# A change to a kernel

A Trainium2 kernel in raw Bass. Each change is traced through the code before it is run; then its result is given, and at the end why.

## The inputs

From the reference program:

~~~python
kernel_name = 'mk_adaln_ffn_d4_seqx_r8_6ba9fa'
~~~

The reference program's inputs, by name, type and shape:

~~~text
x: float32 [64, 32, 128]
cond_8: float32 [64, 8]
L0_cond_weight: float32 [8, 128, 128]
L0_cond_mask: float32 [128, 128]
L0_cond_bias: float32 [128]
L0_ffn_Wg: float32 [8, 128]
L0_ffn_ln_scale: float32 [8, 128]
L0_ffn_ln_bias: float32 [8, 128]
L0_ffn_W1: float32 [8, 128, 32]
L0_ffn_b1: float32 [8, 32]
L0_ffn_W2: float32 [8, 32, 128]
L0_ffn_b2: float32 [8, 128]
L1_cond_skill_gate: float32 [8, 128, 512]
L1_cond_skill_up: float32 [8, 128, 512]
L1_cond_skill_down: float32 [8, 512, 128]
L1_cond_shared_gate: float32 [128, 512]
L1_cond_shared_up: float32 [128, 512]
L1_cond_shared_down: float32 [512, 128]
L1_ffn_gate_w: float32 [128, 32]
L1_ffn_shared_gate_w: float32 [128, 256]
L1_ffn_shared_up_w: float32 [128, 256]
L1_ffn_shared_down_w: float32 [256, 128]
L1_ffn_routed_gate_w: float32 [32, 128, 256]
L1_ffn_routed_up_w: float32 [32, 128, 256]
L1_ffn_routed_down_w: float32 [32, 256, 128]
L2_cond_W_base: float32 [128, 128]
L2_cond_b_base: float32 [128]
L2_cond_As: float32 [8, 16, 128]
L2_cond_Bs: float32 [8, 128, 16]
L2_ffn_weight: float32 [128, 128]
L2_ffn_ln_gamma: float32 [128]
L2_ffn_ln_beta: float32 [128]
L3_cond_W_up: float32 [8, 256, 128]
L3_cond_b_up: float32 [8, 256]
L3_cond_W_gate: float32 [8, 256, 128]
L3_cond_b_gate: float32 [8, 256]
L3_cond_W_down: float32 [8, 128, 256]
L3_cond_b_down: float32 [8, 128]
L3_ffn_k0: bool [256, 512]
L3_ffn_k1: bool [512, 512]
L3_ffn_k2: bool [512, 128]
L3_ffn_s0: float32 []
L3_ffn_s1: float32 []
L3_ffn_s2: float32 []
~~~

## The kernel

This version passes the check below. Parts that the changes do not touch are left out, as marked.

~~~python
from contextlib import ExitStack
import numpy as np
import concourse.bass as bass
from concourse import mybir
F32 = mybir.dt.float32
F32R = mybir.dt.float32r
BF16 = mybir.dt.bfloat16
I32 = mybir.dt.int32
U8 = mybir.dt.uint8
ALU = mybir.AluOpType
ENGINE = mybir.EngineType
ACT = mybir.ActivationFunctionType
AX_X = mybir.AxisListType.X
P = 128
NSEQ, SEQ = 64, 32
NTOK = NSEQ * SEQ
NT = NTOK // P
SPT = P // SEQ
CH = 512
NC = NTOK // CH
TPC = CH // P
E = 8
H0 = 32
I1 = 512
EF, IF = 32, 256
I3 = 256
R2 = 16
# ... lines 28 to 32 left out
GF = NT + EF - 1
# ... lines 34 to 40 left out
B1, BF = I1 // P, IF // P
EARLY = NC // 2
UNIT_G1 = NC * B1
UNIT_FS = UNIT_G1 + G1
UNIT_FR = UNIT_FS + EARLY * BF
UNIT_FT = UNIT_FR + GF
# ... lines 47 to 93 left out
        self.sem, self.n = sem, 0
# ... lines 95 to 105 left out
def at_least(e, sem, value):
    if value > 0:
        e.wait_ge(sem, value)
def bc(ap, n):
    return ap.unsqueeze(2).broadcast_to([ap.shape[0], ap.shape[1], n])
def bm(ap, m):
    return ap.unsqueeze(1).broadcast_to([ap.shape[0], m, ap.shape[1]])
def split(ap, m):
    return ap.rearrange("p (m n) -> p m n", m=m)
# ... lines 115 to 118 left out
def block(b):
    return slice(b * P, (b + 1) * P)
def chunk(c):
    return slice(c * CH, (c + 1) * CH)
def run(chain):
    for _ in chain:
# ... lines 125 to 133 left out
    core = Core()
    core.nc, core.ctx, core.A, core.out = nc, ctx, A, out
    core.where32, core.where16 = where32, where16
    core.S = Signals(nc, ctx)
    memory(core)
    return core
def memory(core):
# ... lines 141 to 146 left out
    def put(name, shape, dt=F32, at=top):
        tensor = nc.alloc_sbuf_tensor_at(name, shape, dt, offset=at[0])
        at[0] += -(-int(np.prod(shape[1:])) * size_of[dt] // 32) * 32
        return tensor
    core.cst = put("cst", [P, sum(n for _, n in core.where32.values())])
    core.csb = put("csb", [P, sum(n for _, n in core.where16.values())], BF16)
    core.xT = put("xT", [P, NTOK])
    core.mixT = put("mixT", [P, NTOK + 2 * P])
    core.small = put("small", [P, 2048])
    core.scratch = put("scratch", [P, 1088])
    core.ints = put("ints", [P, 1024], I32)
    core.hotb1 = put("hotb1", [P, E], BF16)
    core.hotb3 = put("hotb3", [P, E], BF16)
    core.at1 = put("at1", [P, SPT * G1], BF16)
    core.at3 = put("at3", [P, SPT * G3], BF16)
    core.xg = put("xg", [P, RINGX, P])
    core.gated = put("gated", [P, 2, I1])
    core.hid = put("hid", [P, 3, I1])
    core.compared = put("compared", [P, NT * EF])
    core.hotF = put("hotF", [P, NT * EF], BF16)
    core.upto = put("upto", [P, (2 + EF) * NT], BF16)
    core.shared1 = put("shared1", [P, W1C])
    core.sharedF = put("sharedF", [P, W1F])
# ... lines 170 to 176 stand in the diff
    core.s3 = put("s3", [P, 3])
    core.w3 = put("w3", [P, RING3, W3C])
    ring, feed = top[0], top[0] + RING1 * W1C * 4
    core.w1 = put("w1", [P, RING1, W1C])
    core.wf = put("wf", [P, RINGF, W1F], at=[ring])
    core.bhi = put("bhi", [P, 2, 4 * CH], F32R, at=[ring])
    core.blo = put("blo", [P, 2, 4 * CH], F32R, at=[ring + 8 * CH * 4])
    assert max(16 * CH * 4, RINGF * W1F * 4) <= RING1 * W1C * 4
    at = [feed]
    core.l0w = put("l0w", [P, (E + 1) * P], at=at)
    core.maskT = core.l0w[:, E * P:]
    core.cond_all = put("cond_all", [P, E * NSEQ], at=at)
    core.scaled = put("scaled", [P, 2, E, CH], at=at)
    core.l0p = put("l0p", [P, L0P], at=at)
    core.w10, core.w20 = core.l0p[:, 0:E * H0], split(core.l0p[:, E * H0:E * H0 + 2 * P], 2)
    core.lnsT, core.wg0, core.b10, core.l0b = (core.l0p[:, L0P - b:L0P - a] for a, b in (
        (E + 3, 3 * E + 3), (3, E + 3), (1, 3), (0, 1)))
    core.b10s = put("b10s", [P, 2], at=at)
    core.w10s = put("w10s", [P, E * H0], at=at)
    core.w10b = put("w10b", [P, E * H0], at=at)
    core.b20 = put("b20", [E, 3 * P], at=at)
    core.b20p = put("b20p", [E, 3 * P], BF16, at=at)
    core.oh0 = put("oh0", [P, NT * E], BF16, at=at)
    core.ohT = put("ohT", [E, NTOK], BF16, at=at)
    core.gated0 = put("gated0", [P, 2, CH], at=at)
    core.h0 = put("h0", [P, 2, 2, CH], at=at)
    core.yT = put("yT", [P, NTOK], at=at)
    core.xhat = put("xhat", [P, NT, P], at=at)
    assert at[0] <= end, (at[0], end)
    at = [feed]
    core.mix_rows = put("mix_rows", [P, NT, P], at=at)
    core.sorted_rows = put("sorted_rows", [P, NT, P], at=at)
    core.sortedT = put("sortedT", [P, NTOK], at=at)
    core.routed = put("routed", [P, NTOK], at=at)
    there = [at[0]]
    core.lanes_hot = put("lanes_hot", [P, NT, P], BF16, at=there)
    core.tiles_hot = put("tiles_hot", [P, NT, 2 * NT], BF16, at=there)
    core.rows2 = put("rows2", [P, NT, P], at=at)
    assert there[0] <= at[0]
    core.xn = put("xn", [P, NTOK], at=at)
# ... lines 217 to 222 stand in the diff
    assert at[0] <= end, (at[0], end)
    at = [feed]
    core.ahi = put("ahi", [P, 2, 4 * CH], F32R, at=at)
    core.alo = put("alo", [P, 2, 4 * CH], F32R, at=at)
    core.uhi = put("uhi", [P, NTOK], F32R, at=at)
    core.ulo = put("ulo", [P, NTOK], F32R, at=at)
    core.uT = core.mixT
    core.x_out = split(core.mixT[:, 0:NTOK], NT)
    core.bank = [core.ctx.enter_context(nc.psum_tensor(f"bank{i}", [P, CH], F32)) for i in range(8)]
    core.small_at = core.ints_at = 0
    def dram(name, n):
        return nc.dram_tensor(name, [n, P], F32).ap()
    core.mix_dram = dram("mix_dram", NTOK)
    core.routed_dram = dram("routed_dram", NTOK)
    small_tiles(core)
def c32(core, name, rows=P):
    at, n = core.where32[name]
    return core.cst[0:rows, at:at + n]
def c16(core, name, rows=P):
    at, n = core.where16[name]
    return core.csb[0:rows, at:at + n]
def some(core, n):
    core.small_at += n
    assert core.small_at <= core.small.shape[1], core.small_at
    return core.small[:, core.small_at - n:core.small_at]
# ... lines 248 to 252 left out
def small_tiles(core):
    core.cond2, core.condT, core.gate_w, core.halves = some(core, E), some(core, NSEQ), some(core, EF), some(core, NT)
    core.minus1, core.ex, core.warm = some(core, 1), some(core, E), some(core, 1)
    core.wpair, core.hpair, core.hfirst = some(core, 1), some(core, E), some(core, E)
    core.wones, core.atf = core.scratch[:, 0:P], core.scratch[:, P:P + SPT * G1]
    core.route1, core.route3 = Core(), Core()
    for r, groups in ((core.route1, G1), (core.route3, G3)):
# ... lines 260 to 262 left out
        r.upto, r.place = some(core, E), some(core, 1)
        r.src, r.dst, r.first = some_ints(core, SPT * groups), some_ints(core, SPT * groups), some_ints(core, groups)
    core.scale1 = some(core, SPT * G1)
    core.var = [some(core, TPC) for _ in range(2 * NC)]
    core.rstd = [some(core, TPC) for _ in range(2 * NC)]
    core.stats0, core.best0, core.stats2 = some(core, 6 * NT), some(core, NT), some(core, 6 * NT)
# ... lines 269 to 275 stand in the diff
    core.last_scale = some(core, 1)
def entries(core, engine, table, first, n, most):
    return core.nc.values_load_multi_w_load_instructions(
        table[0:1, first:first + n], engines=(engine,), min_val=0, max_val=most,
# ... lines 280 to 288 left out
def sync_program(core, e):
    A, S = core.A, core.S
    e.dma_start(core.xT[:, chunk(0)], A["xT"][:, chunk(0)]).then_inc(S["got_xT0"], 16)
    e.dma_start(core.cond_all[:, :], A["cond_all"].partition_broadcast(P)).then_inc(S["got_cond_all"], 16)
    e.dma_start(core.cond2[0:NSEQ, :], A["cond"]).then_inc(S["got_cond"], 16)
    e.dma_start(core.cond2[NSEQ:P, :], A["cond"]).then_inc(S["got_cond"], 16)
    e.dma_start(core.xT[:, chunk(2)], A["xT"][:, chunk(2)]).then_inc(S["got_xT2"], 16)
# ... lines 296 to 302 stand in the diff
    e.dma_start(core.sharedF[:, :], A["w1f"][0]).then_inc(S["got_sharedF"], 16)
    e.wait_ge(S["route_first"], 1)
    for g in range(G1):
        if g >= RING1:
            e.wait_ge(S["down"], UNIT_G1 + g - RING1 + 1)
        row, = entries(core, ENGINE.SP, core.route1.first, g, 1, E * P)
        e.dma_start(core.w1[:, g % RING1, :], rows_of(A["w1c"])[bass.ds(row, P), :]).then_inc(S[f"got_w1_{g % RING1}"], 16)
        if g == RING1:
            e.wait_ge(S["x1"], NC)
            for name, at, n in (("k0", 0, 2 * F3), ("k1", 2 * F3, 4 * F3), ("k2", 6 * F3, 4 * P)):
                e.dma_start(core.kraw[:, at:at + n], A[name]).then_inc(S["got_k"], 16)
# ... lines 314 to 316 left out
    for c in range(NC):
        e.wait_ge(S["mix_rows"], c + 1)
        e.dma_start(tiles_of(core.mix_dram[c * CH:(c + 1) * CH]), core.mix_rows[:, c * TPC:(c + 1) * TPC, :]).then_inc(S["kept_mix"], 16)
    e.wait_ge(S["firstF"], 1)
    e.wait_ge(S["down"], UNIT_FS)
    for p in range(GF):
# ... lines 323 to 327 left out
        e.dma_start(core.wf[:, p % RINGF, :], rows_of(A["w1f"])[bass.ds(row, P), :]).then_inc(pair_ring(core, p)[0], 16)
    e.wait_ge(S["unsorted"], 16 * NT)
    e.wait_ge(S["sourceF"], 1)
    for c in range(NC):
        e.dma_start(core.rows2[:, c * TPC:(c + 1) * TPC, :], tiles_of(core.routed_dram[c * CH:(c + 1) * CH])).then_inc(S[f"back_{c}"], 16)
# ... lines 333 to 335 left out
    for c in range(NC):
        e.wait_ge(S["turned4"], c + 1)
        e.dma_start(tiles_of(core.out)[:, c * TPC:(c + 1) * TPC, :], core.x_out[:, c * TPC:(c + 1) * TPC, :]).then_inc(S["stored"], 16)
    e.wait_ge(S["stored"], 16 * NC)
def sync_third(core, e, i):
    row, = entries(core, ENGINE.SP, core.route3.first, i, 1, (E - 1) * P)
    e.dma_start(core.w3[:, i % RING3, :], rows_of(core.A["w3c"])[bass.ds(row, P), :]).then_inc(core.S[f"got_w3_{i % RING3}"], 16)
def gpsimd_program(core, e):
    S = core.S
    e.memset(core.halves, -0.5).then_inc(S["halves"], 1)
    e.wait_ge(S["got_l0p"], 16)
    e.tensor_tensor(split(core.w10s[:, :], E), split(core.w10, E), bc(core.lnsT[:, 0:E], H0), ALU.mult).then_inc(S["w10s"], 1)
    e.tensor_tensor(split(core.w10b[:, :], E), split(core.w10, E), bc(core.lnsT[:, E:2 * E], H0), ALU.mult).then_inc(S["w10b"], 1)
# ... lines 349 to 357 left out
    e.memset(core.routed[:, :], 0.0).then_inc(S["routed_zero"], 1)
# ... lines 359 to 364 left out
    for t in range(NT):
        e.wait_ge(S["sink"], SINK_FR + t + EF)
        e.indirect_dma_start(core.routed_dram, bass.IndirectOffsetOnAxis(core.sourceF[:, t:t + 1], 0),
                             core.routed[:, block(t)], None).then_inc(S["unsorted"], 16)
# ... lines 369 to 375 left out
def gpsimd_power(core, e, n):
    e.wait_ge(core.S["var"], n + 1)
    e.tensor_tensor(core.rstd[n], core.var[n], core.halves[:, 0:TPC], ALU.pow).then_inc(core.S["rstd"], 1)
def gpsimd_columns(core, e, r, g):
    for s, at in enumerate(entries(core, ENGINE.Pool, r.src, SPT * g, SPT, NTOK - SEQ)):
        made = e.tensor_copy(core.xg[:, g % RINGX, s * SEQ:(s + 1) * SEQ], core.xT[:, bass.ds(at, SEQ)])
# ... lines 382 to 390 left out
def transposes(core, e, k, of):
    for t in range(TPC):
        last = e.transpose(core.bank[k][:, block(t)], of(t), c32(core, "ident"))
    return last
def tensor_maps(core, e):
    S, bank = core.S, core.bank
# ... lines 397 to 409 left out
def tensor_routing(core, e):
    S, b = core.S, core.bank[7]
    for _ in range(13):
        yield
    for nth, r in ((1, core.route1), (2, core.route3)):
        W = SPT * r.groups
# ... lines 416 to 424 left out
        e.matmul(b[:, E:2 * E], c16(core, "ones"), r.hotb[:, :], start=True, stop=True).then_inc(S["route_ranks"], 1)
# ... lines 426 to 429 left out
        made = e.matmul(b[0:1, 160:160 + W], c16(core, "ones")[:, 0:1], r.at[:, :], start=True, stop=True)
# ... lines 431 to 441 left out
    e.matmul(b[:, NSEQ:NSEQ + 1], c32(core, "ones"), core.absw, start=True, stop=True).then_inc(S["prepared2"], 1)
def tensor_layer0(core, e, c):
    S, bank = core.S, core.bank
    i = c % 2
    b0, b1, b2, b3 = (4 * i + k for k in range(4))
# ... lines 447 to 460 left out
        made = e.matmul(bank[b2][:, t * E:(t + 1) * E], core.yT[:, tile[t]], core.wg0, start=True, stop=True)
    made.then_inc(S["logits0"], 1)
    at_least(e, S["x1"], c - 1)
    transposes(core, e, b1, lambda t: core.yT[:, tile[t]]).then_inc(S["y_turned"], 1)
# ... lines 465 to 472 left out
        made = e.transpose(half[:, block(t)], core.oh0[:, j * E:(j + 1) * E], c16(core, "ident"))
# ... lines 474 to 479 left out
    transposes(core, e, b3, lambda t: core.xhat[:, c * TPC + t, :]).then_inc(S["xhat_turned"], 1)
    yield
    for h, k, k2 in ((0, b0, b2), (1, b3, b1)):
# ... lines 483 to 490 left out
        e.matmul(bank[k][:, :], core.w10s[:, block(h)], core.yT[:, chunk(c)], start=True, stop=True).then_inc(S["up0"], 1)
# ... lines 492 to 497 left out
    to = bank[b1][:, :]
# ... lines 499 to 501 left out
        made = e.matmul(to, core.b20p[:, block(n)], core.ohT[:, chunk(c)], start=False, stop=n == 2)
    made.then_inc(S["out0"], 1)
def tensor_first(core, e, n, w, width, xT, wide):
    S, bank = core.S, core.bank
# ... lines 506 to 513 left out
        made = e.matmul(bank[u][:, at + b * P:at + (b + 1) * P], w[:, width + b * P:width + (b + 1) * P], xT, start=True, stop=True)
    made.then_inc(S["gu"], 1)
def tensor_first_shared(core, e, n, w, b, width, xT):
    S, bank = core.S, core.bank
    e.matmul(bank[n % 2][:, :], w[:, block(b)], xT, start=True, stop=True)
    e.matmul(bank[2 + n % 2][:, :], w[:, width + b * P:width + (b + 1) * P], xT, start=True, stop=True).then_inc(S["gu"], 1)
def tensor_mixture1(core, e):
    S, bank = core.S, core.bank
# ... lines 522 to 537 left out
    def second_products(n):
        e.wait_ge(S["hid"], n + 1)
# ... lines 540 to 565 left out
def tensor_ffn1(core, e):
    S, bank = core.S, core.bank
    def shared_first(n, c, b):
        e.wait_ge(S["hid"], n - 1)
# ... lines 570 to 572 left out
    def shared_second(n, s, b):
        if b == 0:
            e.wait_ge(S["sink"], s - 1)
        e.wait_ge(S["hid"], n + 1)
        e.matmul(bank[4 + s % 2][:, :], core.sharedF[:, 2 * IF + b * P:2 * IF + (b + 1) * P], core.hid[:, n % 3, :],
                 start=b == 0, stop=b == BF - 1).then_inc(S["down"], 1)
    core.tensor_shared_first, core.tensor_shared_second = shared_first, shared_second
# ... lines 580 to 584 left out
    def turn_mixture(c):
        if c == 0:
            e.wait_ge(S["prepared2_read"], 1)
        at_least(e, S["mix_rows"], c)
        transposes(core, e, 7, lambda t: core.mixT[:, block(c * TPC + t)]).then_inc(S["mix_turned"], 1)
    e.wait_ge(S["sink"], SINK_FS)
    for j in range(NT):
        made = e.matmul(split(bank[6][:, :], EF)[:, :, j], core.mixT[:, block(j)], core.gate_w, start=True, stop=True)
    made.then_inc(S["logitsF"], 1)
    first_products(0)
    turn_mixture(0)
    first_products(1)
    e.wait_ge(S["uptoF"], 1)
    for k in range(3):
        e.matmul(bank[5][0:EF, k:k + 1], split(core.upto[:, (2 - k) * NT:(2 - k + EF) * NT], EF)[:, :, NT - 1],
                 c16(core, "ones")[:, 0:1], start=True, stop=True)
    e.matmul(bank[6][:, :], c16(core, "not_before"), core.hotF[:, :], start=True, stop=False)
# ... lines 602 to 609 stand in the diff
            e.wait_ge(S["lanes_hot"], 1 + j // (NT // 2))
        made = e.matmul(bank[6][:, 0:2 * NT], core.lanes_hot[:, j, :], core.tiles_hot[:, j, :], start=j == 0, stop=j == NT - 1)
    made.then_inc(S["sourced"], 1)
    e.wait_ge(S["ofpair"], 1)
    for k in range(3):
        made = e.matmul(bank[5][:, 64 * (k + 1):64 * (k + 1) + GF], core.ofpair[:, block(k - 1)] if k else c32(core, "ones", EF),
# ... lines 616 to 622 left out
    def turn(t):
# ... lines 624 to 629 left out
        e.transpose(bank[6 + t % 2][:, 0:P], core.sorted_rows[:, t, :], c32(core, "ident")).then_inc(S["sorted_turned"], 1)
    def first_pair(p):
        n = UNIT_FR + p
        got, earlier = pair_ring(core, p)
        e.wait_ge(got, 16 * (earlier + p // RINGF + 1))
        e.wait_ge(S["hid"], n - 1 if p < 2 else n - 3)
# ... lines 636 to 638 left out
    def second_pair(p):
        n, s = UNIT_FR + p, SINK_FR + p
        e.wait_ge(S["sink"], s - 1)
        e.wait_ge(S["hid"], n + 1)
        for b in range(BF):
            made = e.matmul(bank[4 + s % 2][:, 0:P], core.hid[:, n % 3, block(b)], core.wf[:, p % RINGF, 2 * IF + b * P:2 * IF + (b + 1) * P],
                            start=b == 0, stop=b == BF - 1)
        made.then_inc(S["down"], 1)
    turn(0)
    turn(1)
    for p in range(GF + 2):
        if p + 2 < NT:
            turn(p + 2)
        if p < GF:
# ... lines 653 to 659 stand in the diff
        core.tensor_shared_first(UNIT_FT + m, EARLY + m // BF, m % BF)
    def second_products(m):
        core.tensor_shared_second(UNIT_FT + m, SINK_FT + m // BF, m % BF)
    def turn_back(c):
# ... lines 664 to 682 stand in the diff
        for t in range(TPC):
# ... lines 684 to 719 stand in the diff
        e.wait_ge(S["clipped"], c + 1)
        e.matmul(bank[c][:, :], core.wq[:, :], core.xn[:, chunk(c)], start=True, stop=True).then_inc(S["quantised"], 1)
def tensor_mixture3(core, e):
    S, bank = core.S, core.bank
    def first_products(i):
# ... lines 725 to 727 left out
        e.wait_ge(S["hid"], n - 3)
# ... lines 729 to 731 left out
    def second_products(i):
        n = UNIT_G3 + i
        at_least(e, S[f"sink3_{i % 2}"], i // 2 - 1)
        e.wait_ge(S["hid"], n + 1)
# ... lines 736 to 760 left out
def tensor_ffn3(core, e):
    S, bank = core.S, core.bank
    for what, c, f in ffn3_order():
# ... lines 764 to 772 left out
        if what == "turn":
            e.wait_ge(S["x4"], c + 1)
            transposes(core, e, 6 + c % 2, lambda t: core.xT[:, block(c * TPC + t)]).then_inc(S["x4_turned"], 1)
# ... lines 776 to 792 left out
def scalar_program(core, e):
    A, S = core.A, core.S
    e.dma_start(core.l0w[:, :], A["l0w"]).then_inc(S["got_l0w"], 16)
    e.dma_start(core.l0p[:, :], A["l0p"]).then_inc(S["got_l0p"], 16)
    e.dma_start(core.xT[:, chunk(1)], A["xT"][:, chunk(1)]).then_inc(S["got_xT1"], 16)
    e.dma_start(core.xT[:, chunk(3)], A["xT"][:, chunk(3)]).then_inc(S["got_xT3"], 16)
    e.dma_start(core.b20[:, 0:P], A["b20"]).then_inc(S["got_b20"], 16)
    e.dma_start(core.csb[:, :], A["csb"]).then_inc(S["got_csb"], 16)
    e.dma_start(core.condT[0:E, :], A["condT"]).then_inc(S["got_kept"], 16)
    e.dma_start(core.gate_w, A["gate_w"]).then_inc(S["got_kept"], 16)
# ... lines 803 to 809 left out
def scalar_maps(core, e):
    S = core.S
    for c in range(NC):
        for _ in range(E // 2 - 1):
# ... lines 814 to 817 left out
        e.activation(core.yT[:, chunk(c)], core.bank[4 * (c % 2)][:, :], ACT.Identity, bias=core.l0b[:, 0:1],
                     scale=1.0).then_inc(S["yT"], 1)
        yield
def scalar_routing(core, e):
    S = core.S
    for _ in range(10):
# ... lines 824 to 826 left out
    e.activation(core.ex, core.cond2, ACT.Exp, bias=core.minus1, scale=1.0).then_inc(S["ex"], 1)
def scalar_layer0(core, e, c):
    S, bank = core.S, core.bank
    i = c % 2
    b0, b1, b2, b3 = (4 * i + k for k in range(4))
# ... lines 832 to 834 left out
    e.activation(core.ohT[:, chunk(c)], bank[b2][0:E, 0:CH // 2].bitcast(BF16), ACT.Copy).then_inc(S["ohT"], 1)
    e.wait_ge(S["xhat_turned"], c + 1)
    e.activation(core.yT[:, chunk(c)], bank[b3][:, :], ACT.Copy).then_inc(S["xh_turned"], 1)
    yield
    for h, k in ((0, b0 if c < 3 else b3), (1, b3)):
# ... lines 840 to 845 left out
        e.activation(core.gated0[:, h, :], bank[k][:, :], ACT.Gelu, bias=core.b10s[:, h:h + 1], scale=1.0).then_inc(S["gelu0"], 1)
    yield
def scalar_gate(core, e, n, width, func, k):
    S = core.S
    at_least(e, S["hid"], n - 1)
    e.wait_ge(S["gu"], n + 1)
    e.activation(core.gated[:, n % 2, 0:width], core.bank[k][:, 0:width], func).then_inc(S["gated"], 1)
def scalar_mixture1(core, e):
    for n in range(UNIT_FS):
        scalar_gate(core, e, n, CH, ACT.Gelu_apprx_tanh, n % 2)
        yield
def scalar_ffn1(core, e):
    S, bank = core.S, core.bank
    def rows_of_mixture(c):
        e.wait_ge(S["mix_turned"], c + 1)
        if c == 0:
            e.wait_ge(S["score"], 1)
        for t in range(TPC):
# ... lines 864 to 877 stand in the diff
    tile(0)
    tile(1)
    for p in range(GF):
        if p + 2 < NT:
            tile(p + 2)
        scalar_gate(core, e, UNIT_FR + p, IF, ACT.Silu, (UNIT_FR + p) % 4)
def scalar_layer2(core, e):
# ... lines 885 to 900 stand in the diff
        n = UNIT_G3 + i
        e.wait_ge(S["hid"], n - 1)
        e.wait_ge(S["gu"], n + 1)
        for b in range(I3 // P):
            made = e.activation(core.gated[:, n % 2, block(b)], bank[n % 4][:, block(b)], ACT.Silu,
                                bias=core.w3[:, i % RING3, 3 * I3 + b:3 * I3 + b + 1], scale=1.0)
        made.then_inc(S["gated"], 1)
    def sink(i):
# ... lines 909 to 911 left out
        at = entries(core, ENGINE.Activation, core.route3.dst, SPT * i, SPT, NTOK + 2 * P - SEQ)
        e.wait_ge(S["down"], n + 1)
        at_least(e, S["sink3_0"], i // 2)
        for q in range(SPT):
            made = e.activation(core.uT[:, bass.ds(at[q], SEQ)], bank[4 + i % 4][:, q * SEQ:(q + 1) * SEQ], ACT.Identity,
                                bias=core.w3[:, i % RING3, W3C - 1:W3C], scale=1.0)
# ... lines 918 to 923 left out
def scalar_ffn3(core, e):
    S, bank = core.S, core.bank
    def high_half(c):
# ... lines 927 to 929 left out
        e.activation(core.uhi[:, chunk(c)], core.uT[:, chunk(c)], ACT.Copy).then_inc(S["u_high"], 1)
    high_half(0)
    for what, c, f in ffn3_order():
# ... lines 933 to 936 left out
        if what == "turn":
            e.wait_ge(S["x4_turned"], c + 1)
            e.activation(core.x_out[:, c * TPC:(c + 1) * TPC, :], split(bank[6 + c % 2][:, :], TPC), ACT.Copy).then_inc(S["turned4"], 1)
# ... lines 940 to 942 left out
        if what == "first":
            if c >= 2:
                e.wait_ge(S["made3"], PLACE3["second", c - 2, 3])
            e.activation(core.ahi[:, c % 2, chunk(f)], bank[n % 6][:, :], ACT.Relu).then_inc(S["high3"], 1)
        else:
            if c >= 2:
                e.wait_ge(S["third3"], c - 1)
            e.activation(core.bhi[:, c % 2, chunk(f)], bank[n % 6][:, :], ACT.Relu).then_inc(S["high3"], 1)
def vector_program(core, e):
    step = Steps(core.S["vector_steps"])
# ... lines 953 to 959 left out
def first_max(core, e, step, logits, m, n, best, tmp, hot, done=None):
# ... lines 961 to 973 left out
    made = e.tensor_tensor(hot, tmp, bc(top, n), ALU.is_equal)
# ... lines 975 to 979 left out
def mean_var(core, e, step, stats, n, index, eps):
    v = stats.rearrange("p (j k) -> p k j", k=6)
    total, apart, minus = (some(core, n) for _ in range(3))
    var = core.var[index]
    a = step(e.tensor_tensor(total, v[:, 1, :], v[:, 4, :], ALU.add))
    b = step(e.tensor_tensor(apart, v[:, 1, :], v[:, 4, :], ALU.subtract))
    c = step(e.tensor_tensor(var, v[:, 2, :], v[:, 5, :], ALU.add))
    e.wait_ge(step.sem, a)
    step(e.tensor_scalar(minus, total, -0.5, None, ALU.mult))
    e.wait_ge(step.sem, b)
    b = step(e.tensor_tensor(apart, apart, apart, ALU.mult))
    e.wait_ge(step.sem, c)
    c = step(e.tensor_scalar(var, var, 1.0 / P, eps, ALU.mult, ALU.add))
# ... lines 993 to 998 stand in the diff
    e.wait_ge(step.sem, s)
    s = step(e.tensor_tensor(rest[:, 0:n], x, parts[:, 0:n], ALU.subtract))
    e.wait_ge(step.sem, s)
    s = step(e.tensor_copy(parts[:, n:2 * n], rest[:, 0:n]))
    e.wait_ge(step.sem, s)
    s = step(e.tensor_tensor(rest[:, n:2 * n], rest[:, 0:n], parts[:, n:2 * n], ALU.subtract))
    e.wait_ge(step.sem, s)
    e.tensor_copy(parts[:, 2 * n:3 * n], rest[:, n:2 * n]).then_inc(done, 1)
def vector_scalings(core, e):
    S, nseq = core.S, CH // SEQ
    for c in range(NC):
        for g in range(E):
# ... lines 1011 to 1020 left out
            e.tensor_tensor(split(core.scaled[:, c % 2, g, :], nseq), split(core.xT[:, chunk(c)], nseq),
                            bc(core.cond_all[:, g * NSEQ + c * nseq:g * NSEQ + (c + 1) * nseq], SEQ), ALU.mult).then_inc(S["scaled"], 1)
# ... lines 1023 to 1025 left out
    S, cond = core.S, core.cond2
# ... lines 1027 to 1046 left out
    t1, t2, w, scaled, both = some(core, E), some(core, E), some(core, 2), some(core, 2), some(core, 1)
# ... lines 1048 to 1074 left out
def vector_route(core, e, step, nth, r):
    S, groups, b = core.S, r.groups, core.bank[7]
    W = SPT * groups
# ... lines 1078 to 1082 left out
    pair, high, to = (core.scratch[0:1, 624 + k * SPT * G1:624 + k * SPT * G1 + W] for k in range(3))
# ... lines 1084 to 1091 left out
    s = step(e.tensor_tensor_scan(r.upto, c32(core, "ones")[:, 0:E], ngroups, 0.0, ALU.mult, ALU.add))
# ... lines 1093 to 1105 left out
        step(e.tensor_scalar(core.wones, c32(core, "ones"), core.wpair, None, ALU.mult))
# ... lines 1107 to 1110 left out
    e.tensor_scalar(r.at[:, :], c32(core, "place")[:, 0:W], r.place, None, ALU.is_equal).then_inc(S["route_at"], 1)
# ... lines 1112 to 1129 left out
    e.tensor_scalar(r.src[0:1, :], high, float(SEQ), None, ALU.mult).then_inc(S["route_src"], 1)
# ... lines 1131 to 1133 left out
    e.tensor_tensor(to, to, b[0:1, 160:160 + W], ALU.mult).then_inc(S["route_read"], 1)
    e.wait_ge(S["route_read"], nth)
    e.tensor_tensor(r.dst[0:1, :], to, spill, ALU.add).then_inc(S["route_dst"], 1)
# ... lines 1137 to 1140 left out
    for _ in range(6):
# ... lines 1142 to 1144 left out
def vector_prepare2(core, e, step):
    S, b = core.S, core.bank[7]
    inv = some(core, 1)
    e.wait_ge(S["got_w2"], 16 * 6)
    e.tensor_reduce(core.absw, core.wraw[:, :], AX_X, ALU.add, apply_absolute_value=True).then_inc(S["absw"], 1)
# ... lines 1150 to 1157 left out
    s = step(e.reciprocal(inv, inv))
    yield
    e.wait_ge(step.sem, s)
    s = step(e.tensor_scalar(core.wq[:, :], core.wraw[:, :], inv, MAGIC, ALU.mult, ALU.add))
    e.wait_ge(step.sem, s)
# ... lines 1163 to 1168 stand in the diff
    b0, b1, b2, b3 = (4 * i + k for k in range(4))
    tiles = range(c * TPC, (c + 1) * TPC)
    if c == 0:
        e.wait_ge(S["b10_shift"], 1)
        e.wait_ge(S["got_l0p"], 16)
# ... lines 1174 to 1177 left out
    for t in range(TPC):
        s = step(e.bn_stats(core.stats0[:, 6 * tiles[t]:6 * tiles[t] + 6], bank[b1][:, block(t)]))
    e.wait_ge(step.sem, s)
    minus = mean_var(core, e, step, core.stats0[:, 6 * c * TPC:6 * (c + 1) * TPC], TPC, c, 1e-5)
# ... lines 1182 to 1184 left out
    e.wait_ge(S["rstd"], c + 1)
    for t in range(TPC):
        made = e.tensor_scalar(core.xhat[:, tiles[t], :], bank[b1][:, block(t)], minus[:, t:t + 1], core.rstd[c][:, t:t + 1],
                               ALU.add, ALU.mult)
# ... lines 1189 to 1201 left out
    e.tensor_tensor(core.xT[:, chunk(c)], core.xT[:, chunk(c)], bank[b1][:, :], ALU.add).then_inc(S["x1"], 1)
def vector_hidden(core, e, n, width, up):
    S = core.S
    at_least(e, S["down"], n - 2)
    e.wait_ge(S["gated"], n + 1)
    e.tensor_tensor(core.hid[:, n % 3, 0:width], core.gated[:, n % 2, 0:width], up, ALU.mult).then_inc(S["hid"], 1)
def vector_mixture1(core, e, step):
    S, bank, r = core.S, core.bank, core.route1
    def sink_chunk(c):
        e.wait_ge(S["down"], B1 * (c + 1))
        e.tensor_copy(core.mixT[:, chunk(c)], bank[4 + c % 2][:, :]).then_inc(S["sink"], 1)
    def sink_group(g):
# ... lines 1214 to 1219 left out
        for q in range(SPT):
            slot = SPT * g + q
            to = core.mixT[:, bass.ds(at[q], SEQ)]
# ... lines 1223 to 1233 left out
def vector_ffn1(core, e, step):
    S, bank = core.S, core.bank
# ... lines 1236 to 1238 left out
    def sink_chunk(n, s, c):
        e.wait_ge(S["down"], n + 1)
        e.tensor_tensor(core.xT[:, chunk(c)], core.xT[:, chunk(c)], bank[4 + s % 2][:, :], ALU.add).then_inc(S["sink"], 1)
    core.vector_hidden, core.vector_sink_chunk = hidden, sink_chunk
# ... lines 1243 to 1245 left out
    e.tensor_reduce(core.bestF, logits.rearrange("p e j -> p j e"), AX_X, ALU.max).then_inc(S["bestF"], 1)
# ... lines 1247 to 1275 left out
    for h in range(2):
        e.tensor_tensor(core.lanes_hot[:, h * HT:(h + 1) * HT, :], bm(c32(core, "iota_mid"), HT),
                        bc(place[:, h * HT:(h + 1) * HT], P), ALU.is_equal).then_inc(S["lanes_hot"], 1)
    columns, of_expert, pair = some(core, 3)[0:EF, :], some(core, 2)[0:EF, :], some(core, 1)[0:EF, :]
# ... lines 1280 to 1285 left out
        step(e.tensor_scalar(core.ofpair[:, block(k)], c32(core, "ones", EF), of_expert[:, 1 - k:2 - k], None, ALU.mult))
# ... lines 1287 to 1291 left out
    e.tensor_scalar(core.begunF, c32(core, "group", EF)[:, 0:GF], pair, None, ALU.is_ge).then_inc(S["ofpair"], 1)
# ... lines 1293 to 1312 left out
    def sink_pair(p):
# ... lines 1314 to 1318 left out
        to = core.routed[:, bass.ds(at, P)]
        e.wait_ge(S["down"], n + 1)
        e.wait_ge(S["sink"], s)
        e.scalar_tensor_tensor(to, bank[4 + s % 2][:, 0:P], core.maskF[:, p:p + 1], to, ALU.mult, ALU.add).then_inc(S["sink"], 1)
    for p in range(GF + 2):
        if p < GF:
            n = UNIT_FR + p
            vector_hidden(core, e, n, IF, bank[n % 4][:, IF:2 * IF])
        if 0 <= p - 2 < GF:
# ... lines 1328 to 1334 stand in the diff
        core.vector_sink_chunk(UNIT_FT + BF * m + BF - 1, SINK_FT + m, EARLY + m)
    def routed(c):
        e.wait_ge(S["back_turned"], c + 1)
        e.wait_ge(S["sink"], SINK_FS + c + 1 if c < EARLY else SINK_FT + c - EARLY + 1)
        e.tensor_tensor(core.xT[:, chunk(c)], core.xT[:, chunk(c)], bank[BANKS2[c][0]][:, :], ALU.add).then_inc(S["x2"], 1)
    def lowered(c):
        if c == 0:
            e.wait_ge(S["prepared2_read"], 1)
        e.wait_ge(S["lowered"], c + 1)
        e.tensor_tensor(split(core.hsT[:, c, :], nseq), split(bank[BANKS2[c][1]][:, :], nseq),
                        bc(core.wx[:, c * nseq:(c + 1) * nseq], SEQ), ALU.mult).then_inc(S["hsT"], 1)
    def spread(c):
# ... lines 1347 to 1358 stand in the diff
    hidden(0)
    hidden(1)
# ... lines 1361 to 1386 stand in the diff
    e.tensor_reduce(core.top2, peak, AX_X, ALU.max).then_inc(S["top2"], 1)
    e.wait_ge(S["top_turned"], 1)
    e.tensor_reduce(core.top_row[0:1, :], bank[6][0:1, 0:P], AX_X, ALU.max).then_inc(S["top_row"], 1)
    e.wait_ge(S["top_spread"], 1)
# ... lines 1391 to 1394 left out
    def clipped(c):
        part = core.xn[:, chunk(c)]
        e.tensor_scalar(part, part, core.most, core.least, ALU.min, ALU.max).then_inc(S["clipped"], 1)
    def added(c):
        e.wait_ge(S["quantised"], c + 1)
        e.scalar_tensor_tensor(core.xT[:, chunk(c)], bank[c][:, :], core.beta, core.xT[:, chunk(c)], ALU.mult, ALU.add).then_inc(S["x3"], 1)
# ... lines 1401 to 1405 left out
def vector_signs(core, e, step):
    S, kf, s3 = core.S, core.kf, core.s3
    sign, twice, minus, size = (some(core, 2) for _ in range(4))
# ... lines 1409 to 1434 left out
def vector_mixture3(core, e, step):
    S, bank = core.S, core.bank
    def hidden(i):
# ... lines 1438 to 1444 left out
        made.then_inc(S["hid"], 1)
# ... lines 1446 to 1459 left out
def vector_ffn3(core, e):
    S, bank = core.S, core.bank
    def low_half(c):
        e.wait_ge(S["u_high"], c + 1)
        e.tensor_tensor(core.ulo[:, chunk(c)], core.uT[:, chunk(c)], core.uhi[:, chunk(c)].bitcast(F32),
                        ALU.subtract).then_inc(S["u_low"], 1)
    low_half(0)
    for what, c, f in ffn3_order():
# ... lines 1468 to 1479 left out
        e.scalar_tensor_tensor(low[:, c % 2, chunk(f)], bank[n % 6][:, :], 0.0, high[:, c % 2, chunk(f)].bitcast(F32),
                               ALU.max, ALU.subtract).then_inc(S["evicted3"], 1)
def build(nc, A, out, where32, where16):
    with ExitStack() as ctx:
        core = start(nc, ctx, A, out, where32, where16)
# ... lines 1485 to 1490 left out
def laid_out(x):
    def get(n):
        return np.asarray(x[n])
    def side(blocks):
        a = blocks.reshape(*blocks.shape[:-2], -1, P, blocks.shape[-1])
        return np.moveaxis(a, -3, -2).reshape(*blocks.shape[:-2], P, -1)
    def turned(a):
        return np.swapaxes(a, -1, -2)
    (cst, where32), (csb, where16) = constants()
    tokens = get("x").reshape(NTOK, P)
    cond = get("cond_8")
    arrays = {
        "cst": cst, "csb": csb, "xT": tokens.T, "cond": cond, "condT": cond.T,
        "cond_all": cond.T.reshape(E * NSEQ),
        "l0w": np.concatenate([get("L0_cond_weight").transpose(2, 0, 1).reshape(P, E * P), get("L0_cond_mask").T], 1),
        "l0p": np.concatenate([get("L0_ffn_W1").transpose(1, 0, 2).reshape(P, E * H0), side(get("L0_ffn_W2").reshape(E * H0, P)),
                               get("L0_ffn_ln_scale").T, get("L0_ffn_ln_bias").T, get("L0_ffn_Wg").T,
                               get("L0_ffn_b1").reshape(2, P).T, get("L0_cond_bias").reshape(P, 1)], 1),
# ... lines 1509 to 1515 stand in the diff
                               side(np.concatenate([get("L1_cond_shared_down")[None], get("L1_cond_skill_down")]))
                               for n in ("gate", "up", "down")], 2),
        "w1f": np.concatenate([np.concatenate([get(f"L1_ffn_shared_{n}_w")[None], get(f"L1_ffn_routed_{n}_w")])
                               if n != "down" else
                               side(np.concatenate([get("L1_ffn_shared_down_w")[None], get("L1_ffn_routed_down_w")]))
                               for n in ("gate", "up", "down")], 2),
        "w3c": np.concatenate([turned(get("L3_cond_W_up")), turned(get("L3_cond_W_gate")),
                               side(turned(get("L3_cond_W_down"))),
                               *(turned(get("L3_cond_b_" + n).reshape(E, -1, P)) for n in ("up", "gate", "down"))], 2),
    }
    for i in range(3):
        arrays[f"k{i}"] = side(get(f"L3_ffn_k{i}"))
        arrays[f"s{i}"] = get(f"L3_ffn_s{i}").reshape(1)
    return {n: np.ascontiguousarray(a) for n, a in arrays.items()}, where32, where16
def kernel(**inputs):
# ... lines 1531 to 1534 left out
    A = {n: nc.dram_tensor(f"in_{n}", a.shape, mybir.dt.from_np(a.dtype), kind="ExternalInput").ap()
# ... lines 1536 to 1540 left out
~~~

## The check

Each version is built for the chip and then run in the instruction-level simulator with its race detector on. The run must end, and the outputs must be finite and agree with the reference within bounds. A version can fail by a data race, a semaphore race, a deadlock, NaN or inf, wrong values, a read of memory that it has not written, or a refusal by the build. The simulator fills memory that was never written with NaN and refuses most reads of bytes that still belong to an earlier tile.

## Change 1, to the kernel above

~~~diff
--- before.py
+++ after.py
@@ -170,7 +170,9 @@
     core.adaT = put("adaT", [P, P])
     core.wbT = put("wbT", [P, P])
     core.adbT = put("adbT", [P, P])
-    core.bb2 = put("bb2", [1, P])
+    core.bb2 = put("bb2", [3, 3 * P])
+    core.bb2p = put("bb2p", [3, 3 * P], BF16)
+    core.bb2r = put("bb2r", [3, P], BF16)
     core.lng2 = put("lng2", [P, 2])
     core.wraw = put("wraw", [P, P])
     core.wq = put("wq", [P, P])
@@ -217,6 +219,7 @@
     core.hsT = put("hsT", [P, NC, CH], at=at)
     core.kraw = put("kraw", [P, 2 * F3 + 4 * F3 + 4 * P], U8, at=at)
     core.kf = put("kf", [P, 2 * F3], at=at)
+    core.diag = split(core.kf[:, :], 2)
     core.w3a = put("w3a", [P, F3], F32R, at=at)
     core.w3b = put("w3b", [P, 4 * F3], F32R, at=at)
     core.w3d = put("w3d", [P, 4 * P], F32R, at=at)
@@ -269,7 +272,6 @@
     core.bestF, core.score = some(core, NT), some(core, NT)
     core.sourceF, core.firstF, core.tileF = some_ints(core, NT), some_ints(core, GF), some_ints(core, GF)
     core.ofpair, core.begunF = some(core, 2 * P)[0:EF, :], some(core, GF)[0:EF, :]
-    core.scaled2 = [some(core, TPC) for _ in range(NC)]
     core.maskF = some(core, GF)
     core.absw, core.wx, core.top2, core.top_row = some(core, 1), some(core, NSEQ), some(core, 1), some(core, 1)
     core.beta, core.most, core.least = some(core, 1), some(core, 1), some(core, 1)
@@ -296,7 +298,7 @@
     e.dma_start(core.cst[:, :], A["cst"]).then_inc(S["got_cst"], 16)
     e.dma_start(core.shared1[:, :], A["w1c"][0]).then_inc(S["got_shared1"], 16)
     for to, of in ((core.adaT[:, :], A["adaT"]), (core.wbT[:, :], A["wbT"]), (core.adbT[:, :], A["adbT"]),
-                   (core.bb2[:, :], A["bb2"]), (core.lng2[:, :], A["lng2"]), (core.wraw[:, :], A["wraw"])):
+                   (core.bb2[:, 0:P], A["bb2"].partition_broadcast(3)), (core.lng2[:, :], A["lng2"]), (core.wraw[:, :], A["wraw"])):
         e.dma_start(to, of).then_inc(S["got_w2"], 16)
     for i in range(3):
         e.dma_start(core.s3[:, i:i + 1], A[f"s{i}"].partition_broadcast(P)).then_inc(S["got_s3"], 16)
@@ -602,8 +604,8 @@
     e.matmul(bank[6][:, :], c16(core, "ones"), core.upto[:, 2 * NT:], start=False, stop=True).then_inc(S["rankedF"], 1)
     turn_mixture(1)
     second_products(0)
+    turn_mixture(2)
     first_products(2)
-    turn_mixture(2)
     turn_mixture(3)
     for j in range(NT):
         if j % (NT // 2) == 0:
@@ -653,7 +655,7 @@
             first_pair(p)
         if 0 <= p - 2 < GF:
             second_pair(p - 2)
-BANKS2 = ((6, 7), (0, 1), (2, 3), (4, 5))
+BANKS2 = ((6, 7), (1, 3), (0, 2), (4, 5))
 def tensor_layer2(core, e):
     S, bank = core.S, core.bank
     def first_products(m):
@@ -664,19 +666,21 @@
         if c == 0:
             e.wait_ge(S["sortedT"], NT)
         elif c == 1:
-            e.wait_ge(S["hid"], UNIT_FT + (NC - EARLY) * BF)
-        elif c == 3:
+            e.wait_ge(S["hid"], UNIT_FT + 3)
+        elif c == 2:
+            e.wait_ge(S["hid"], UNIT_FT + 4)
+        else:
             e.wait_ge(S["sink"], SINK_FT + NC - EARLY)
         e.wait_ge(S[f"back_{c}"], 16)
         transposes(core, e, BANKS2[c][0], lambda t: core.rows2[:, c * TPC + t, :]).then_inc(S["back_turned"], 1)
     def lower(c):
-        if c == 0:
-            e.wait_ge(S["got_w2"], 16 * 6)
         e.wait_ge(S["x2"], c + 1)
         e.matmul(bank[BANKS2[c][1]][:, :], core.adaT[:, :], core.xT[:, chunk(c)], start=True, stop=True).then_inc(S["lowered"], 1)
     def adapt(c):
         to = bank[BANKS2[c][0]]
-        e.matmul(split(to[:, :], TPC), c32(core, "ones")[0:1, :], bm(core.bb2[:, :], TPC), start=True, stop=False)
+        if c == 0:
+            e.wait_ge(S["centred"], 1)
+        e.matmul(split(to[:, :], TPC), c16(core, "ones")[0:3, :], bm(core.bb2r[:, :], TPC), start=True, stop=False)
         for t in range(TPC):
             e.matmul(to[:, block(t)], core.xT[:, block(c * TPC + t)], core.wbT[:, :], start=False, stop=False)
         e.wait_ge(S["hsT"], c + 1)
@@ -684,36 +688,48 @@
             made = e.matmul(to[:, block(t)], core.hsT[:, c, block(t)], core.adbT[:, :], start=False, stop=t == TPC - 1)
         made.then_inc(S["adapted"], 1)
     def turn_normed(c):
-        e.wait_ge(S["normed"], c + 1)
-        transposes(core, e, BANKS2[c][1], lambda t: core.rows2[:, c * TPC + t, :]).then_inc(S["norm_turned"], 1)
+        e.wait_ge(S["rows2"], c + 1)
+        e.wait_ge(S["diag"], c + 1)
+        for t in range(TPC):
+            made = e.matmul(bank[BANKS2[c][1]][:, block(t)], core.rows2[:, c * TPC + t, :], core.diag[:, c % 2, block(t)],
+                            start=True, stop=True)
+        made.then_inc(S["norm_turned"], 1)
+    def keep_clock(n):
+        for _ in range(n):
+            e.matmul(bank[7][:, :], c16(core, "ones"), core.csb[:, 0:CH], start=True, stop=True)
     first_products(0)
     first_products(1)
     second_products(0)
     first_products(2)
     second_products(1)
     turn_back(0)
+    turn_back(1)
     first_products(3)
     lower(0)
+    lower(1)
     second_products(2)
     adapt(0)
-    turn_back(1)
     second_products(3)
-    lower(1)
     turn_back(2)
     adapt(1)
-    turn_normed(0)
     lower(2)
     turn_back(3)
+    turn_normed(0)
     adapt(2)
+    lower(3)
     turn_normed(1)
-    lower(3)
     adapt(3)
     turn_normed(2)
+    e.wait_ge(S["xnT"], 1)
+    keep_clock(8)
     turn_normed(3)
+    keep_clock(7)
     e.wait_ge(S["top2"], 1)
     e.transpose(bank[6][0:1, 0:P], core.top2, c32(core, "ident")).then_inc(S["top_turned"], 1)
+    keep_clock(2)
     e.wait_ge(S["top_row"], 1)
     e.matmul(bank[6][:, 0:1], c32(core, "ones")[0:1, :], core.top_row[0:1, :], start=True, stop=True).then_inc(S["top_spread"], 1)
+    keep_clock(3)
     for c in range(NC):
         if c == 0:
             e.wait_ge(S["wq"], 1)
@@ -864,14 +880,21 @@
             j = c * TPC + t
             made = e.activation(core.mix_rows[:, j, :], bank[7][:, block(t)], ACT.Copy, scale=core.score[:, j:j + 1])
         made.then_inc(S["mix_rows"], 1)
-    e.activation(core.warm, c32(core, "ones")[:, 0:1], ACT.Sigmoid)
+    e.activation(core.warm, c32(core, "ones")[:, 0:1], ACT.Sigmoid).then_inc(S["warm"], 1)
     e.wait_ge(S["bestF"], 1)
     e.activation(core.score, core.bestF, ACT.Sigmoid).then_inc(S["score"], 1)
-    scalar_gate(core, e, UNIT_FS, CH, ACT.Silu, UNIT_FS % 2)
+    e.wait_ge(S["warm"], 1)
+    e.activation(core.warm, c32(core, "ones")[:, 0:1], ACT.Silu)
+    def gate(m):
+        scalar_gate(core, e, UNIT_FS + m, CH, ACT.Silu, (UNIT_FS + m) % 2)
+    gate(0)
     rows_of_mixture(0)
-    for m in range(1, EARLY * BF):
-        scalar_gate(core, e, UNIT_FS + m, CH, ACT.Silu, (UNIT_FS + m) % 2)
-        rows_of_mixture(m)
+    gate(1)
+    rows_of_mixture(1)
+    rows_of_mixture(2)
+    gate(2)
+    rows_of_mixture(3)
+    gate(3)
     def tile(t):
         e.wait_ge(S["sorted_turned"], t + 1)
         e.activation(core.sortedT[:, block(t)], bank[6 + t % 2][:, 0:P], ACT.Copy).then_inc(S["sortedT"], 1)
@@ -885,16 +908,21 @@
     S, bank = core.S, core.bank
     for n in range(UNIT_FT, UNIT_G3):
         scalar_gate(core, e, n, CH, ACT.Silu, n % 2)
-    for c in range(NC):
-        b0, b1 = BANKS2[c]
-        e.wait_ge(S["scaled2"], c + 1)
-        for t in range(TPC):
-            made = e.activation(core.rows2[:, c * TPC + t, :], bank[b0][:, block(t)], ACT.Identity,
-                                bias=core.scaled2[c][:, t:t + 1], scale=core.rstd[NC + c][:, t:t + 1])
-        made.then_inc(S["normed"], 1)
+    def rows(c):
+        e.wait_ge(S["stats2"], c + 1)
+        e.activation(core.rows2[:, c * TPC:(c + 1) * TPC, :], split(bank[BANKS2[c][0]][:, :], TPC), ACT.Copy).then_inc(S["rows2"], 1)
+    def columns(c):
         e.wait_ge(S["norm_turned"], c + 1)
-        e.activation(core.xn[:, chunk(c)], bank[b1][:, :], ACT.Identity, bias=core.lng2[:, 1:2],
+        e.activation(core.xn[:, chunk(c)], bank[BANKS2[c][1]][:, :], ACT.Identity, bias=core.lng2[:, 1:2],
                      scale=core.lng2[:, 0:1]).then_inc(S["xnT"], 1)
+    rows(0)
+    rows(1)
+    columns(0)
+    rows(2)
+    columns(1)
+    rows(3)
+    columns(2)
+    columns(3)
 def scalar_mixture3(core, e):
     S, bank = core.S, core.bank
     def gate(i):
@@ -993,6 +1021,17 @@
     e.wait_ge(step.sem, c)
     e.scalar_tensor_tensor(var, apart, 0.25, var, ALU.mult, ALU.add).then_inc(core.S["var"], 1)
     return minus
+def variance(core, e, step, stats, n, index, eps):
+    v = stats.rearrange("p (j k) -> p k j", k=6)
+    apart, var = some(core, n), core.var[index]
+    b = step(e.tensor_tensor(apart, v[:, 1, :], v[:, 4, :], ALU.subtract))
+    c = step(e.tensor_tensor(var, v[:, 2, :], v[:, 5, :], ALU.add))
+    e.wait_ge(step.sem, b)
+    b = step(e.tensor_tensor(apart, apart, apart, ALU.mult))
+    e.wait_ge(step.sem, c)
+    c = step(e.tensor_scalar(var, var, 1.0 / P, eps, ALU.mult, ALU.add))
+    e.wait_ge(step.sem, c)
+    e.scalar_tensor_tensor(var, apart, 0.25, var, ALU.mult, ALU.add).then_inc(core.S["var"], 1)
 def bf16_parts(e, step, x, parts, rest, done):
     n = x.shape[-1]
     s = step(e.tensor_copy(parts[:, 0:n], x))
@@ -1163,6 +1202,25 @@
     s = step(e.tensor_scalar(core.wq[:, :], core.wq[:, :], MAGIC, -1.0, ALU.subtract, ALU.max))
     e.wait_ge(step.sem, s)
     e.tensor_scalar(core.wq[:, :], core.wq[:, :], 1.0, None, ALU.min).then_inc(S["wq"], 1)
+    yield
+    for w in (core.wbT[:, :], core.adbT[:, :], core.bb2[:, 0:P]):
+        mean = some(core, 1)[0:w.shape[0], :]
+        s = step(e.tensor_reduce(mean, w, AX_X, ALU.add))
+        e.wait_ge(step.sem, s)
+        s = step(e.tensor_scalar(mean, mean, -1.0 / P, None, ALU.mult))
+        e.wait_ge(step.sem, s)
+        s = step(e.tensor_scalar(w, w, mean, None, ALU.add))
+        yield
+    e.wait_ge(step.sem, s)
+    bf16_parts(e, step, core.bb2[:, 0:P], core.bb2p, core.bb2[:, P:3 * P], S["bb2p"])
+    yield
+    e.wait_ge(S["bb2p"], 1)
+    mine = [c32(core, "ident", 3)[:, k:k + 1] for k in range(3)]
+    s = step(e.tensor_scalar(core.bb2r[:, :], core.bb2p[:, 0:P], mine[0], None, ALU.mult))
+    e.wait_ge(step.sem, s)
+    s = step(e.scalar_tensor_tensor(core.bb2r[:, :], core.bb2p[:, P:2 * P], mine[1], core.bb2r[:, :], ALU.mult, ALU.add))
+    e.wait_ge(step.sem, s)
+    e.scalar_tensor_tensor(core.bb2r[:, :], core.bb2p[:, 2 * P:3 * P], mine[2], core.bb2r[:, :], ALU.mult, ALU.add).then_inc(S["centred"], 1)
 def vector_layer0(core, e, step, c):
     S, bank = core.S, core.bank
     i = c % 2
@@ -1328,7 +1386,7 @@
             sink_pair(p - 2)
 def vector_layer2(core, e, step):
     S, bank = core.S, core.bank
-    peak, nseq, minus = some(core, NC), CH // SEQ, {}
+    peak, nseq = some(core, NC), CH // SEQ
     def hidden(m):
         core.vector_hidden(UNIT_FT + m)
     def sink_chunk(m):
@@ -1347,12 +1405,15 @@
         e.wait_ge(S["adapted"], c + 1)
         for t in range(TPC):
             j = c * TPC + t
-            s = step(e.bn_stats(core.stats2[:, 6 * j:6 * j + 6], bank[BANKS2[c][0]][:, block(t)]))
-        e.wait_ge(step.sem, s)
-        minus[c] = mean_var(core, e, step, core.stats2[:, 6 * c * TPC:6 * (c + 1) * TPC], TPC, NC + c, 1e-3)
-    def shift(c):
+            made = e.bn_stats(core.stats2[:, 6 * j:6 * j + 6], bank[BANKS2[c][0]][:, block(t)])
+        made.then_inc(S["stats2"], 1)
+        e.wait_ge(S["stats2"], c + 1)
+        variance(core, e, step, core.stats2[:, 6 * c * TPC:6 * (c + 1) * TPC], TPC, NC + c, 1e-3)
+    def diagonals(c):
         e.wait_ge(S["rstd"], NC + c + 1)
-        e.tensor_tensor(core.scaled2[c], minus[c], core.rstd[NC + c], ALU.mult).then_inc(S["scaled2"], 1)
+        at_least(e, S["norm_turned"], c - 1)
+        e.tensor_tensor(split(core.diag[:, c % 2, :], TPC), bm(c32(core, "ident"), TPC), bc(core.rstd[NC + c], P),
+                        ALU.mult).then_inc(S["diag"], 1)
     def highest(c):
         e.wait_ge(S["xnT"], c + 1)
         step(e.tensor_reduce(peak[:, c:c + 1], core.xn[:, chunk(c)], AX_X, ALU.max, apply_absolute_value=True))
@@ -1361,26 +1422,26 @@
     hidden(2)
     sink_chunk(0)
     routed(0)
+    routed(1)
     hidden(3)
     lowered(0)
-    routed(1)
+    lowered(1)
     spread(0)
     sink_chunk(1)
-    lowered(1)
     routed(2)
-    shift(0)
+    diagonals(0)
     spread(1)
     lowered(2)
     routed(3)
-    shift(1)
-    highest(0)
+    diagonals(1)
     spread(2)
     lowered(3)
-    shift(2)
+    highest(0)
+    diagonals(2)
     highest(1)
     spread(3)
-    shift(3)
     highest(2)
+    diagonals(3)
     highest(3)
     gmax = some(core, 1)
     e.wait_ge(step.sem, step.n)
@@ -1509,7 +1570,7 @@
         "b20": get("L0_ffn_b2"),
         "gate_w": get("L1_ffn_gate_w"),
         "adaT": get("L2_cond_As").reshape(E * R2, P).T, "wbT": get("L2_cond_W_base").T,
-        "adbT": get("L2_cond_Bs").transpose(0, 2, 1).reshape(E * R2, P), "bb2": get("L2_cond_b_base").reshape(1, P),
+        "adbT": get("L2_cond_Bs").transpose(0, 2, 1).reshape(E * R2, P), "bb2": get("L2_cond_b_base"),
         "lng2": np.stack([get("L2_ffn_ln_gamma"), get("L2_ffn_ln_beta")], 1), "wraw": get("L2_ffn_weight"),
         "w1c": np.concatenate([np.concatenate([get("L1_cond_shared_" + n)[None], get("L1_cond_skill_" + n)])
                                if n != "down" else
~~~

### Trace

1. The diff in order.
- SBUF: `bb2` grows to [3, 3P], and `bb2p` and `bb2r` (bf16) are new. `diag` is a view of `kf`, and `scaled2` goes.
- The `bb2` DMA broadcasts over 3 partitions.
- `tensor_ffn1` moves `turn_mixture(2)` ahead of `first_products(2)`.
- `BANKS2` becomes (6,7),(1,3),(0,2),(4,5), with new `hid` waits in `turn_back`.
- `lower` loses its `got_w2` wait.
- `adapt` waits `centred` and uses a bf16 bias.
- `turn_normed` multiplies by `diag`; `keep_clock` writes bank 7; the tensor order changes.
- Scalar: `warm` signal, new gate/rows order, `rows`/`columns` with signals `rows2` and `xnT`.
- Vector: `variance`, centring in `vector_prepare2`, `stats2`, `diagonals`, new order. Host: `bb2` loses its reshape.

2. Space. `bb2` adds 1024 bytes, `bb2p` 768 and `bb2r` 256, so 2048 bytes per partition. The total to `end` cannot be formed because `top`, `end` and several sizes are left out. `small` loses 16 columns of `scaled2` and the 32 of `total`/`minus` in layer 2, and gains 3 means.

3. Bias load. `A["bb2"].partition_broadcast(3)` fills [3,P], the form used for `s{i}`, provided the input is one-dimensional; the old `reshape(1, P)` suggests so. `vector_prepare2` waits `got_w2` at 96 before anything, so all six tensors have landed before centring.

4. Centring. For each of `wbT`, `adbT` and `bb2[:, 0:P]`: reduce over the output feature, scale by -1/128, add. Each read of `mean` follows a wait on `step.sem`. After the last trip `e.wait_ge(step.sem, s)` covers all earlier steps too. `bf16_parts` gets n=128, parts at 0..383, rest in `bb2[:, P:3P]` (256 columns). Both fit.

5. `bb2r`. Row k of `bb2r` should hold part k: `mine[k]` is ident[0:3, k], so products are summed with 1 only at row k. Waits separate the three writes. The matmul with three rows of bf16 ones then sums the three parts, giving the centred bias. K=3, N=512, one bank: legal. Does the tensor engine see the centred `wbT`? `adapt(0)` waits `centred`, incremented after the vector engine observed those steps. That orders `wbT`, `adbT` and `bb2r`.

6. Removed `got_w2` wait. `lower(0)` reads `adaT`. Tensor already waited `prepared2_read` in `turn_mixture(0)`, and the printed `absw` reduction behind that chain follows the vector wait on 96. `lower(0)` also waits `x2`. The driver of the generators is left out; whether it drains the extra yields is not visible, though `run` does exhaust a chain.

7. Order in ffn1. Tensor: turn 0, first 1, turn 1, second 0, turn 2, first 2, turn 3. Scalar: gate 0, rows 0, gate 1, rows 1, rows 2, gate 2, rows 3, gate 3. Turn 2 needs `mix_rows` 2, from rows 1, which needs turn 1 and gate 1 (first 1 issued). Second 0 needs `hid` of unit 0. Gate 2 needs first 2, after turn 2. Rows 3 needs turn 3, which needs `mix_rows` 3 from rows 2. There is no cycle. Bank 7 is rewritten only after `mix_rows` c.

8. Does bank 1 get overwritten? Shared unit n uses banks n%2 and 2+n%2. UNIT_FT = 16 + G1 + 4 + 47 = 67 + G1. G1 is left out. The most groups of 4 that the 128 pairs of 64 sequences with two experts each, over 8 experts, can need is (128+24)//4 = 38, giving 105, odd. Then units FT and FT+2 use banks 1,3; FT+1 and FT+3 use 0,2. `turn_back(1)` waits `hid` FT+3, so banks 1 and 3 are finished; `first_products(3)` writes 0,2. `turn_back(2)` waits FT+4, freeing 0 and 2. Were G1 odd, `first_products(3)` would destroy bank 1. The printed lines do not settle G1, but the tight bound and the bank choice agree.

9. Startup of layer 2. Vector: hidden 2, sink 0, routed 0, routed 1, hidden 3. Tensor issues `turn_back(0)` and `turn_back(1)` before first 3; the latter needs hidden 2 only. `routed(1)` needs `back_turned` 2. Then lower 0 and lower 1 need `x2` 1 and 2, both ahead of hidden 3. Second 2 needs hidden 2; adapt 0 needs `hsT` 1 after hidden 3, whose first products are issued. Runs on.

10. Middle. Vector: spread 0, sink 1, routed 2, diagonals 0, spread 1, lowered 2, routed 3, diagonals 1, spread 2. Tensor: adapt 0, second 3, turn_back 2, adapt 1, lower 2, turn_back 3, turn_normed 0, adapt 2. `turn_back(3)` waits the final sink, already ahead on vector. `turn_normed(0)` needs `rows2` 1 and `diag` 1, both available without adapt 2.

11. End. Vector: lowered 3, highest 0, diagonals 2, highest 1, spread 3, highest 2, diagonals 3, highest 3. Scalar: rows 0, rows 1, columns 0, rows 2, columns 1, rows 3, columns 2, columns 3. Highest 1 needs columns 1, after rows 2 (`stats2` 3, spread 2) and turn_normed 1 (`diag` 2). Highest 2 needs rows 3, after spread 3. Turn_normed 3 needs diagonals 3, which waits `norm_turned` 2. No cycle.

12. PSUM readers. Scalar `rows` reads bank b0 only after `stats2`, attached to the last `bn_stats`. The Trainium skill's PSUM page makes any two engines on one bank and quadrant collide; this wait separates them. Bank b1 was read by `lowered(c)`, and `adapt(c)` waited `hsT` c+1 before `turn_normed(c)`. `quantised` into banks 0..3 follows `clipped`, after all `xnT`.

13. `keep_clock`. Bank 7 was last read by `columns(0)`, and `xnT` 1 is waited. The operand `core.csb[:, 0:CH]` needs 512 columns; three printed names give 384 and the full table is left out. Later use of bank 7 starts afresh on the same engine, whose matmuls complete in order.

14. `diag`. Each half is F3 columns, 512 by the four `chunk(f)` slices of layer 3. Reuse of half c%2 waits `norm_turned` c-1, so chunk 2 waits 1 and chunk 3 waits 2. When `vector_signs` writes `kf` is left out.

15. Values. Centred weights make each row mean zero, so rows2.T @ diag(rstd) is the normalised transpose. `variance` keeps the old formula.

16. Weighing. No fault follows from printed lines. The riskiest access is `turn_back(1)` into bank 1, closed by `e.wait_ge(S["hid"], UNIT_FT + 3)` if UNIT_FT is odd. Residual risk lies in space, `csb` width, generator draining and the name `warm`. The forecast is a pass.

Verdict before the run: it passes the check (chance of passing: 77 in 100).

### Result

The version passed the check. It also gave the right result on a Trainium2 chip.

## Why change 1 passed

A near version failed with a data race:

~~~text
PsumBankConflict: PSUM bank conflict (core 0): Activation READ(bank6) and the earlier DVE READ(bank6) both use PSUM bank 6, partitions 0-31, and nothing orders them: the earlier instruction is DVE instruction #608 and engine Activation is only synchronized with DVE instructions through #603.
Prior Instruction I-4584 : DVE BNStats out=[dt.float32@small_53_set+511:[[2048, 128], [1, 6]]] in=[dt.float32@bank6_set+384:[[512, 128], [1, 128]]]  update:S[vector_steps]++1
Current Instruction I-1550 : ACT Activation wait:S[adapted]>=1 out=[dt.float32@rows2_104_set:[[2048, 128], [1, 512]]] in=[dt.float32@bank6_set:[[512, 128], [1, 512]], 0, 1, 0] func=ActivationFunctionType.Copy  update:S[rows2]++1
~~~

From that version to this one:

~~~diff
--- before.py
+++ after.py
@@ -910,5 +910,5 @@
         scalar_gate(core, e, n, CH, ACT.Silu, n % 2)
     def rows(c):
-        e.wait_ge(S["adapted"], c + 1)
+        e.wait_ge(S["stats2"], c + 1)
         e.activation(core.rows2[:, c * TPC:(c + 1) * TPC, :], split(bank[BANKS2[c][0]][:, :], TPC), ACT.Copy).then_inc(S["rows2"], 1)
     def columns(c):
@@ -1406,6 +1406,7 @@
         for t in range(TPC):
             j = c * TPC + t
-            s = step(e.bn_stats(core.stats2[:, 6 * j:6 * j + 6], bank[BANKS2[c][0]][:, block(t)]))
-        e.wait_ge(step.sem, s)
+            made = e.bn_stats(core.stats2[:, 6 * j:6 * j + 6], bank[BANKS2[c][0]][:, block(t)])
+        made.then_inc(S["stats2"], 1)
+        e.wait_ge(S["stats2"], c + 1)
         variance(core, e, step, core.stats2[:, 6 * c * TPC:6 * (c + 1) * TPC], TPC, NC + c, 1e-3)
     def diagonals(c):
~~~

The easiest place to break is `rows(c)`, a new scalar copy of a whole bank that the vector engine's `spread(c)` also reads. `adapt(c)` increments `adapted` once, and that count releases `bn_stats`. A scalar read released by the same count is unordered with it.

The near version did this: `rows` waited `e.wait_ge(S["adapted"], c + 1)`. The message names the pair: DVE BNStats at `bank6_set+384`, the fourth 128-column block of chunk 0, and the ACT copy of 512 columns with `wait:S[adapted]>=1`. The scalar engine was synchronised only through DVE #603, and the read was #608.

Here `made.then_inc(S["stats2"], 1)` sits on the last `bn_stats`, and `rows` waits `stats2` at c + 1. The PSUM page gives the deciding rule: two different engines on one bank and quadrant collide, reads against reads included, and software must order them. The kernel before the change was protected by a longer chain: `scaled2` followed `rstd`, which followed `var`, computed from the statistics.

The other bank hand-overs hold too. `turn_back(1)` waits `UNIT_FT + 3`, `turn_back(2)` waits `UNIT_FT + 4`, and `hsT` separates `lowered(c)` from `turn_normed(c)`.

The trace in hindsight. The forecast was right. Step 12 decided it: it named `rows` against the last `bn_stats`, the collision rule and the `stats2` wait, which is the near version's fault. Steps 2, 6, 8, 13 and 14 rested on left-out lines: the space total, the generator driver, G1, the width of `csb`, and F3 with the other writer of `kf`. Step 8 took G1 as 38 from a bound, giving 105 for UNIT_FT. The pass settles that the build accepts the space and that no checked access there failed; it does not print those values. Step 16 ranked the bank 1 hand-over above the `rows` read; a version without that wait was not run.

To carry over. When a consumer on another engine is moved to read a PSUM bank directly, check that its wait covers the last read by every other engine, or that the other engine's read waits for the consumer, and not only that its wait covers the matmul that filled the bank, since two reads of one bank and quadrant also collide.
